# A change to a kernel

A Trainium2 kernel in raw Bass. Each change is traced through the code before it is run; then its result is given, and at the end why.

## The inputs

From the reference program:

~~~python
kernel_name = 'mk_adaln_d1_jaxref_r8_eb1c79'
~~~

The reference program's inputs, by name, type and shape:

~~~text
L0_attn_hidden_states: float32 [2, 512, 512]
L0_attn_Wq: float32 [4096, 512]
L0_attn_bq: float32 [4096]
L0_attn_Wk: float32 [1024, 512]
L0_attn_bk: float32 [1024]
L0_attn_Wv: float32 [1024, 512]
L0_attn_bv: float32 [1024]
L0_attn_Wo: float32 [512, 4096]
L0_attn_M: float32 [8, 128, 128]
L0_attn_z: float32 [8, 128]
L0_ffn_base_W: float32 [512, 512]
L0_ffn_base_b: float32 [512]
L0_ffn_router_W: float32 [15, 512]
L0_ffn_router_b: float32 [15]
L0_ffn_A: float32 [8, 16, 512]
L0_ffn_B: float32 [8, 512, 16]
L0_ffn_expert_map: int32 [15]
L0_c: float32 [2, 512]
L0_wmod: float32 [512, 3072]
~~~

## The kernel

This version passes the check below. Parts that the changes do not touch are left out, as marked.

~~~python
from contextlib import ExitStack
import concourse.bass as bass
from concourse import mybir
F32 = mybir.dt.float32
F32R = mybir.dt.float32r
I32 = mybir.dt.int32
ALU = mybir.AluOpType
ACT = mybir.ActivationFunctionType
AX = mybir.AxisListType
P = 128
B, S, HID = 2, 512, 512
HEADS, D = 8, 128
G = 4
KC = HID // P
TILES = B * S // P
TPB = TILES // B
UNITS = B * HEADS
E, R = 8, 16
NR = 2 * E - 1
ER = E * R
FW = HID + ER + NR + 1
FH = FW // 2
FB = HID - FH
EPS_DEN = 1e-6
EPS_LN = 1e-5
GATE_MIN = 0.25
# ... lines 27 to 35 stand in the diff
            return ctx.enter_context(nc.sbuf_tensor(name, shape, dt))
        def sem(name):
            return ctx.enter_context(nc.semaphore(name))
        x_sb = sb("x_sb", [P, TILES, HID])
        hn = sb("hn", [P, 2, HID])
        hfull = sb("hfull", [P, 2, HID])
        HT = sb("HT", [P, B, 2, KC, S], F32R)
        WQ = sb("WQ", [P, 2, HEADS, KC, D], F32R)
        sig, ql = [], []
        for b in range(B):
# ... lines 46 to 52 stand in the diff
        ident = sb("ident", [P, P])
        zcol = sb("zcol", [P, HEADS, 32])
        rfull = sb("rfull", [P, S])
        rrow = sb("rrow", [P, S], F32R)
        gates = sb("gates", [P, 2, B, HID])
        mrow = sb("mrow", [P, HID])
        et = sb("et", [P, 2, S])
        brow = sb("brow", [P, FW], F32R)
        pick = sb("pick", [P, HEADS], F32R)
        pick_b = sb("pick_b", [P, 2], F32R)
        msk = sb("msk", [P, 8])
# ... lines 64 to 68 left out
        mods = sb("mods", [P, 4, KC, B])
        stat = sb("stat", [P, TILES, 2, 6])
        mv = sb("mv", [P, 2, TILES, 2])
        rs = sb("rs", [P, 2, 6, TILES])
# ... lines 73 to 81 left out
        WQf = WQ[:, :, :, :, :].rearrange("p l h k d -> p (l h k d)")
        qhi = [HTf[:, 0, :].rearrange("p (h s) -> p h s", h=HEADS),
               WQf[:, 0:HEADS * S].rearrange("p (h s) -> p h s", h=HEADS)]
        h2 = HTf[:, 1, 0:2 * 2 * HID].rearrange("p (a l k t) -> p a l k t", a=2, l=2, k=KC)
        fhi = WQf[:, HEADS * S:HEADS * S + KC * FW].rearrange("p (k n) -> p k n", k=KC)
        flo3 = HTf[:, 1, 4 * HID:4 * HID + 3 * FW].rearrange("p (k n) -> p k n", k=3)
# ... lines 88 to 93 stand in the diff
        ps_main = [bank[0], bank[1]]
        ps_den = bank[2]
        ps_bc = [bank[3], bank[4]]
        ps_t = [bank[5], bank[6]]
        ps_h = bank[3:7]
        ps_mod = bank[7]
        ps_ffn = [[bank[5], bank[6]], [bank[3], bank[4]]]
        def mod_bank(i):
            return (ps_den if i == 1 else ps_mod)[:, :]
# ... lines 103 to 109 stand in the diff
        bias_in = sem("bias_in")
        const = sem("const")
        ec_ready, silu_ready = sem("ec_ready"), sem("silu_ready")
        setup = sem("setup")
        mask_ready, zcol_ready, brow_ready = sem("mask_ready"), sem("zcol_ready"), sem("brow_ready")
        mod_done, mrow_ready, modT_done, mods_ready = sem("mod_done"), sem("mrow_ready"), sem("modT_done"), sem("mods_ready")
        gate_done, gate_ready = sem("gate_done"), sem("gate_ready")
# ... lines 117 to 126 stand in the diff
        fr_done, f_done, rmax_ready, rexp_ready, route, hw_ready = sem("fr_done"), sem("f_done"), sem("rmax_ready"), sem("rexp_ready"), sem("route"), sem("hw_ready")
        hwT_done, hwh_ready, hwl_ready, l_done = sem("hwT_done"), sem("hwh_ready"), sem("hwl_ready"), sem("l_done")
        fg_ready, res_ready, out_in = sem("fg_ready"), sem("res_ready"), sem("out_in")
        block = ctx.enter_context(nc.Block())
        item = {name: i for i, name in enumerate(ITEMS)}
        def slot(name):
            return item[name] % RING
# ... lines 134 to 136 left out
        def _(sp):
            def released(name):
                i = int(name[-1]) if name != "lb" else 0
                if name.startswith("mod"):
# ... lines 141 to 149 stand in the diff
            def load(name):
                n = item[name]
                if n >= RING:
                    released(ITEMS[n - RING])
                dst = ring[:, n % RING, :]
                i = int(name[-1]) if name != "lb" else 0
                if name.startswith("mod"):
                    src = wmod_d[MODS[i][1]]
                elif name.startswith("wq"):
                    src = wq_d[i]
                elif name.startswith("wo"):
                    src = wo_d[i]
                elif name.startswith("fw"):
                    dst = dst[:, 0:2 * FW].rearrange("p (k n) -> p k n", k=2)[:, :, 0:FW - 1]
# ... lines 164 to 169 stand in the diff
                sp.dma_start(x_sb[:, t, :], x_d[t]).then_inc(x_in[t], 16)
            load("mod0")
            load("mod1")
            load("wq0")
            sp.dma_start(bqs[:, 0, :], bq_d).then_inc(bq_in, 16)
            sp.dma_start(zin[:, :], z_d).then_inc(z_in, 16)
            for t in range(TPB, TILES):
                sp.dma_start(x_sb[:, t, :], x_d[t]).then_inc(x_in[t], 16)
            load("wq1")
            sp.dma_start(mT[:, :, :], m_d).then_inc(m_in, 16)
# ... lines 180 to 187 left out
        def _(pool):
            pool.memset(sct[:, :, :], 0.0).then_inc(const, 1)
            pool.memset(ident[:, :], 0.0).then_inc(const, 1)
# ... lines 191 to 194 left out
            pool.memset(braw, 0.0).then_inc(const, 1)
            pool.wait_ge(const, 5)
            for p in (0, 32):
# ... lines 198 to 224 stand in the diff
            pool.memset(flo1[:, FW - 1:FW].bitcast(F32), 0.0).then_inc(const, 1)
            for i in range(2):
                landed(pool, f"fw{i}")
                src = ring[:, slot(f"fw{i}"), 0:2 * FW].rearrange("p (k n) -> p k n", k=2)[:, :, 0:FW - 1]
# ... lines 229 to 246 stand in the diff
                                      scale=mods[:, 2 * layer + 1, k, b:b + 1])
            def ln1_chunk(n):
# ... lines 249 to 256 stand in the diff
            def ln2_tile(t):
                n = TILES + t
                act.wait_ge(t_done, n + 1)
                act.wait_ge(mods_ready, 4)
                act.wait_ge(lo_ready, n - 1)
                if t >= 2:
                    act.wait_ge(f_done, t - 1)
                for k in range(KC):
                    ins = modulate(n, 1, t // TPB, k, hfull[:, n % 2, k * P:(k + 1) * P], ps_den[:, k * P:(k + 1) * P])
                ins.then_inc(full_ready, 1)
                act.wait_ge(full_ready, n + 1)
                act.activation(h2[:, t % 2, 0, :, :].rearrange("p k t -> p (k t)"), hfull[:, n % 2, :],
                               ACT.Copy).then_inc(hi_ready, 1)
            def exp_q(u):
                act.wait_ge(q_done, u + 1)
                if u == 0:
                    act.wait_ge(bq_ready, 1)
# ... lines 274 to 276 left out
                act.activation(et[:, u % 2, :], ps_main[u % 2][:, :], ACT.Relu, bias=bqs[:, 2, h:h + 1], scale=-1.0).then_inc(neg_ready, 1)
                act.wait_ge(neg_ready, u + 1)
                act.activation(et[:, u % 2, :], et[:, u % 2, :], ACT.Exp, scale=-1.0).then_inc(e_ready, 1)
            def q_hi(n):
                b, h = divmod(n, HEADS)
                if h == 0:
                    act.wait_ge(q_done, HEADS * (b + 1))
                act.wait_ge(qn_ready, n + 1)
# ... lines 285 to 319 stand in the diff
                    t = s - 2
                    act.wait_ge(rmax_ready, t + 1)
# ... lines 322 to 324 left out
        def _(dve):
            steps = [0]
            def step(ins):
                steps[0] += 1
                ins.then_inc(setup, 1)
                dve.wait_ge(setup, steps[0])
# ... lines 331 to 335 left out
            def stats(n, layer, t):
                dve.bn_stats(stat[:, t, layer, :], x_sb[:, t, :]).then_inc(st_ready, 1)
                dve.wait_ge(st_ready, 2 * n + 1)
                dve.bn_aggr(mv[:, layer, t, :], stat[:, t, layer, :]).then_inc(st_ready, 1)
            def rsqrt(n, layer, lo, hi):
# ... lines 341 to 345 left out
                for i in range(3):
                    if hi - lo == 1:
                        step(dve.scalar_tensor_tensor(out=t, in0=y, scalar=hv, in1=y, op0=ALU.mult, op1=ALU.mult))
                    else:
                        step(dve.tensor_tensor(t, y, y, ALU.mult))
                        step(dve.tensor_tensor(t, t, hv, ALU.mult))
                    ins = dve.scalar_tensor_tensor(out=y, in0=t, scalar=1.5, in1=y, op0=ALU.add, op1=ALU.mult)
                    if i < 2:
                        step(ins)
# ... lines 355 to 367 stand in the diff
                dve.wait_ge(wqh_ready, h + 1)
                src = ring[:, slot(f"wq{h // 4}"), :].rearrange("p (h n) -> p h n", h=4)[:, h % 4, :]
                hi, lo = (WQ[:, l, h, :, :].rearrange("p k d -> p (k d)") for l in range(2))
# ... lines 371 to 377 stand in the diff
                else:
                    step(dve.tensor_reduce(dst, src, AX.X, ALU.add))
                    dve.tensor_scalar(dst, dst, 1.0, None, ALU.add).then_inc(mods_ready, 1)
            def gate_finish(n):
                dve.wait_ge(gate_done, n + 1)
# ... lines 383 to 389 stand in the diff
                                         op1=ALU.mult).then_inc(gate_ready, 1)
            def sig_q(u):
                b, h = divmod(u, HEADS)
                dve.wait_ge(e_ready, u + 1)
                dve.scalar_tensor_tensor(out=sig[b][:, h, :], in0=ps_main[u % 2][:, :], scalar=bqs[:, 1, h:h + 1],
                                         in1=et[:, u % 2, :], op0=ALU.add, op1=ALU.max).then_inc(sig_ready, 1)
            def recip(b, half):
                cols = slice(half * S // 2, (half + 1) * S // 2)
                dve.wait_ge(den_done, 2 * b + 2)
                step(dve.tensor_scalar(rfull[:, cols], ps_den[:, cols], EPS_DEN, None, ALU.add))
                step(dve.reciprocal(rfull[:, cols], rfull[:, cols]))
                if half == 1:
                    if b == 1:
                        dve.wait_ge(bc_done, HEADS)
                    step(dve.tensor_scalar(rrow[:, :], rfull[:, :], 1.0, None, ALU.mult))
                    dve.scalar_tensor_tensor(out=rrow[:, :], in0=rrow[:, :].bitcast(F32), scalar=msk[:, 0:1],
                                             in1=rfull[:, :], op0=ALU.mult, op1=ALU.add).then_inc(rrow_ready, 1)
            def q_norm(n):
                b, h = divmod(n, HEADS)
                dve.wait_ge(bc_done, n + 1)
# ... lines 410 to 424 stand in the diff
            dve.wait_ge(st_ready, 2 * TPB)
            rsqrt(0, 0, 0, TPB)
            for t in range(TPB):
                apply(t, 0, t)
            dve.wait_ge(const, 3)
            idq = ident[:, :].rearrange("p (j i) -> p j i", j=4)
            for a in range(2):
                step(dve.tensor_tensor(pick[:, 4 * a:4 * a + 4], idq[:, :, a], idq[:, :, a + 2], ALU.add))
            step(dve.tensor_reduce(msk[:, 2:3], idq[:, :, 2:4], AX.XY, ALU.add))
            step(dve.tensor_scalar(msk[:, 0:1], msk[:, 2:3], -1.0, None, ALU.mult))
            step(dve.tensor_scalar(msk[:, 1:2], ident[:, 32:33], -1.0, None, ALU.mult))
# ... lines 436 to 517 stand in the diff
                dve.tensor_tensor(et[:, 0, :], ps_main[t % 2][:, :], gates[:, 0, b, :], ALU.mult).then_inc(og_ready, 1)
                dve.wait_ge(og_ready, t + 1)
                dve.tensor_tensor(x_sb[:, t, :], et[:, 0, :], x_sb[:, t, :], ALU.add).then_inc(x2_ready, 1)
# ... lines 521 to 525 left out
            def route_weights(t):
# ... lines 527 to 538 left out
                dve.tensor_tensor(hw.rearrange("p (e r) -> p e r", e=E),
                                  ps_ffn[t % 2][1][:, FB:FB + ER].rearrange("p (e r) -> p e r", e=E),
                                  w8s.unsqueeze(2).broadcast_to([P, E, R]), ALU.mult).then_inc(hw_ready, 1)
            def hw_lo(t):
                dve.wait_ge(hwh_ready, t + 1)
                dve.tensor_tensor(hwT[:, 1, :], ps_mod[:, 0:P], hwT[:, 0, :].bitcast(F32), ALU.subtract).then_inc(hwl_ready, 1)
            def ffn_out(t):
                b = t // TPB
                dve.wait_ge(l_done, t + 1)
                dve.tensor_tensor(et[:, 1, 0:FH], ps_ffn[t % 2][0][:, 0:FH], gates[:, 1, b, 0:FH], ALU.mult).then_inc(fg_ready, 1)
                dve.tensor_tensor(et[:, 1, FH:HID], ps_ffn[t % 2][1][:, 0:FB], gates[:, 1, b, FH:HID], ALU.mult).then_inc(fg_ready, 1)
# ... lines 550 to 561 stand in the diff
                    dve.wait_ge(st_ready, 2 * (TILES + s + 1))
                if 0 <= s - 3 < TILES:
                    hw_lo(s - 3)
# ... lines 565 to 590 stand in the diff
                                    skip_group_check=True)
                ins.then_inc(mod_done, 1)
            def mod_transpose(i):
                pe.wait_ge(mrow_ready, i + 1)
                for k in range(KC):
                    ins = pe.transpose(mod_bank(i)[:, k * P:(k + 1) * P], mod_row(i)[:, k * P:(k + 1) * P], ident[:, :])
                ins.then_inc(modT_done, 1)
            def gate_rows(n, i):
                pe.wait_ge(mrow_ready, i + 1)
# ... lines 600 to 607 stand in the diff
            def ln1_transpose(t):
                pe.wait_ge(hn_ready, t + 1)
                if t >= TPB:
                    pe.wait_ge(full_ready, KC)
# ... lines 612 to 618 stand in the diff
                pe.wait_ge(hn_ready, TILES + t + 1)
                if t == 0:
                    pe.wait_ge(rrow_ready, 2)
# ... lines 622 to 633 stand in the diff
                for k in range(KC):
                    if h == 0:
                        pe.wait_ge(lo_ready, KC * b + k + 1)
                    for w, a in ((0, 0), (0, 1), (1, 0)):
                        ins = pe.matmul(ps_main[u % 2][:, :], WQ[:, w, h, k, :], HT[:, b, a, k, :],
                                        start=(n == 0), stop=(n == 3 * KC - 1))
                        n += 1
                ins.then_inc(q_done, 1)
            def den(b, a):
                pe.wait_ge(sig_ready, HEADS * b + 4 * a + 4)
# ... lines 644 to 650 stand in the diff
                    ins = pe.matmul(ps_den[32 * j:32 * j + 32, :], zcol[:, 4 * a + j, :], sig[b][:, 4 * a + j, :],
                                    start=(a == 0), stop=(a == 1), skip_group_check=True)
                ins.then_inc(den_done, 1)
            def spread(n):
                b, h = divmod(n, HEADS)
                if h == 0:
                    pe.wait_ge(rrow_ready, b + 1)
                if n >= 2:
                    pe.wait_ge(qn_ready, n - 1)
                pe.matmul(ps_bc[n % 2][:, :], pick[:, h:h + 1].broadcast_to([P, P]), rrow[:, :], start=True,
                          stop=True).then_inc(bc_done, 1)
            def fold(h):
                pe.wait_ge(wos_ready, h + 1)
                if h == 0:
                    pe.wait_ge(m_in, 16)
# ... lines 666 to 672 stand in the diff
                if heads[0] == 0:
                    if t == 0:
                        pe.wait_ge(mwl_ready, HEADS)
# ... lines 676 to 687 stand in the diff
            def ffn(t):
                pe.wait_ge(lo_ready, TILES + t + 1)
                if t == 0:
                    pe.wait_ge(fwl_ready, KC)
                    pe.wait_ge(const, 8)
                if t == 1:
                    pe.wait_ge(qn_ready, UNITS)
# ... lines 695 to 698 left out
                for half in (1, 0):
                    dst = ps_ffn[t % 2][half][:, 0:FH]
                    cols = slice(half * FH, (half + 1) * FH)
                    pe.matmul(dst, pick_b[:, 0:1].broadcast_to([P, P]), brow[:, cols], start=True, stop=False)
                    for k in range(KC):
                        pe.matmul(dst, h2[:, t % 2, 0, k, :], fhi[:, k, cols], start=False, stop=False)
                        pe.matmul(dst, h2[:, t % 2, 0, k, :], flo(k)[:, cols], start=False, stop=False)
                        ins = pe.matmul(dst, h2[:, t % 2, 1, k, :], fhi[:, k, cols], start=False, stop=(k == KC - 1))
                    ins.then_inc(fr_done if half else f_done, 1)
# ... lines 708 to 714 stand in the diff
            def lora(t):
                pe.wait_ge(hwl_ready, t + 1)
                if t == 0:
                    pe.wait_ge(lbl_ready, 1)
                for dst, cols in ((ps_ffn[t % 2][0][:, 0:FH], slice(0, FH)), (ps_ffn[t % 2][1][:, 0:FB], slice(FH, HID))):
# ... lines 720 to 770 stand in the diff
                    ln2_transpose(s - 1)
                if 0 <= s - 3 < TILES:
# ... lines 773 to 812 left out
~~~

## The check

Each version is built for the chip and then run in the instruction-level simulator with its race detector on. The run must end, and the outputs must be finite and agree with the reference within bounds. A version can fail by a data race, a semaphore race, a deadlock, NaN or inf, wrong values, a read of memory that it has not written, or a refusal by the build. The simulator fills memory that was never written with NaN and refuses most reads of bytes that still belong to an earlier tile. The race detector takes semaphore waits and drains, with what follows from them, as order. Queue order serves between TensorE's matmuls and transposes, except in the row-tile case below; on another engine it does not order a compute instruction's write after an earlier compute instruction's read, whatever the distance. It also counts as data races, when nothing orders them, two engines on one PSUM bank and 32-partition quadrant, reads included; two matmuls from different row tiles of one tiling mode into one bank and quadrant; and two Pool instructions in which different Q7 cores both read or both write the same 16 partitions, the cores being counted from each operand's start partition. A wait on an engine's compute instruction covers its earlier compute instructions. Most reads of SBUF or PSUM bytes last written under another tensor's name are refused, padding included.

## Change 1, to the kernel above

~~~diff
--- before.py
+++ after.py
@@ -27,9 +27,11 @@
 SCALING = 2.0
 RING = 3
 SLOT = G * HID
-MODS = [("sa", 0), ("ca", 1), ("ga", 2), ("sb", 3), ("cb", 4), ("gb", 5)]
-ITEMS = ["mod0", "mod1", "wq0", "wq1", "mod2"] + [f"wo{h}" for h in range(HEADS)] \
-    + ["mod3", "mod4", "fw0", "fw1", "lb", "mod5"]
+MODS = [("sa", 0), ("ca", 1), ("ga", 2), ("gb", 5), ("sb", 3), ("cb", 4)]
+MOD_STEPS = {2: 2, 5: 3, 9: 4, 11: 5}
+FOLD_STEPS = {8: (0, 1), 9: (2,), 10: (3,), 11: (4,), 12: (5,), 13: (6,), 14: (7,)}
+ITEMS = ["mod0", "mod1", "wq0", "wq1", "mod2", "mod3", "wo0", "wo1", "wo2", "wo3", "mod4", "wo4", "wo5", "mod5",
+         "wo6", "wo7", "fw0", "fw1", "lb"]
 def build(nc, x_d, c_d, wmod_d, wq_d, bq_d, z_d, wo_d, m_d, fw_d, lb_d, bb_d, rb_d, map_d, out_d):
     with ExitStack() as ctx:
         def sb(name, shape, dt=F32):
@@ -46,7 +48,10 @@
             at = nc.sbuf_base
             sig.append(sb(f"sig{b}", [P, HEADS, S]))
             ql.append(nc.alloc_sbuf_tensor_at(f"ql{b}", [P, HEADS, S], F32R, offset=at))
-        MW = sb("MW", [P, 2, HEADS, HID], F32R)
+        MW_hi = sb("MW_hi", [P, HEADS, HID], F32R)
+        at = nc.sbuf_base
+        wosum = sb("wosum", [P, HEADS, HID])
+        MW = [MW_hi, nc.alloc_sbuf_tensor_at("MW_lo", [P, HEADS, HID], F32R, offset=at)]
         ring = sb("ring", [P, RING, SLOT])
         mT = sb("mT", [P, HEADS, D])
         lb_hi = sb("lb_hi", [P, HID], F32R)
@@ -88,6 +93,8 @@
         flo1 = WQf[:, HEADS * S + KC * FW:HEADS * S + (KC + 1) * FW]
         lbs = [lb_hi[:, :], WQf[:, HEADS * S + (KC + 1) * FW:HEADS * S + (KC + 1) * FW + HID]]
         braw = gates[:, 0, :, :].rearrange("p b n -> p (b n)")[:, 0:FW]
+        def ln_tile(n):
+            return et[:, n % 2, :] if n in (2, 3) else hn[:, n % 2, :]
         def flo(k):
             return flo3[:, k, :] if k < 3 else flo1
         bank = [ctx.enter_context(nc.psum_tensor(f"bank{i}", [P, 512], F32)) for i in range(8)]
@@ -103,7 +110,7 @@
         def mod_row(i):
             return (rfull if i == 1 else mrow)[:, :]
         def gate_bank(n):
-            return ps_den if n == 0 else ps_mod
+            return ps_mod if n % 2 else ps_den
         x_in = [sem(f"x_in{t}") for t in range(TILES)]
         ring_in = [sem(f"ring_in{s}") for s in range(RING)]
         c_in, z_in, bq_in, m_in, map_in = sem("c_in"), sem("z_in"), sem("bq_in"), sem("m_in"), sem("map_in")
@@ -117,10 +124,12 @@
         gate_tmp = sem("gate_tmp")
         st_ready, newton = sem("st_ready"), sem("newton")
         hn_ready, t_done, full_ready, hi_ready, lo_ready = sem("hn_ready"), sem("t_done"), sem("full_ready"), sem("hi_ready"), sem("lo_ready")
-        wqh_ready, wql_ready = sem("wqh_ready"), sem("wql_ready")
+        wq_first = sem("wq_first")
+        wqh_ready, wql_ready, wql_pool = sem("wqh_ready"), sem("wql_ready"), sem("wql_pool")
         q_done, neg_ready, e_ready, bq_ready, sig_ready = sem("q_done"), sem("neg_ready"), sem("e_ready"), sem("bq_ready"), sem("sig_ready")
         den_done, r_ready, rrow_ready = sem("den_done"), sem("r_ready"), sem("rrow_ready")
-        bc_done, qn_ready, qh_act, qh_pool, ql_ready = sem("bc_done"), sem("qn_ready"), sem("qh_act"), sem("qh_pool"), sem("ql_ready")
+        bc_done, qn_ready, qh_act, qh_pool = sem("bc_done"), sem("qn_ready"), sem("qh_act"), sem("qh_pool")
+        ql_ready, ql_pool = sem("ql_ready"), sem("ql_pool")
         woa_ready, wos_ready, mw_done, mwh_ready, mwl_ready = sem("woa_ready"), sem("wos_ready"), sem("mw_done"), sem("mwh_ready"), sem("mwl_ready")
         fwh_ready, fwl_ready, lbh_ready, lbl_ready = sem("fwh_ready"), sem("fwl_ready"), sem("lbh_ready"), sem("lbl_ready")
         o_done, og_ready, x2_ready = sem("o_done"), sem("og_ready"), sem("x2_ready")
@@ -141,9 +150,9 @@
                     sp.wait_ge(mod_done, i + 1)
                 elif name.startswith("wq"):
                     sp.wait_ge(wqh_ready, 4 * i + 4)
-                    sp.wait_ge(wql_ready, 4 * i + 4)
+                    sp.wait_ge(wql_pool if i else wql_ready, HEADS // 2)
                 elif name.startswith("wo"):
-                    sp.wait_ge(mw_done, i + 1)
+                    sp.wait_ge(wos_ready, i + 1)
                 elif name.startswith("fw"):
                     sp.wait_ge(fwh_ready, i + 1)
                     sp.wait_ge(fwl_ready, 2 * i + 2)
@@ -164,6 +173,9 @@
                     src = fw_d[:, 2 * i:2 * i + 2, :]
                 else:
                     dst, src = dst[:, 0:HID], lb_d
+                if name == "wq0":
+                    sp.dma_start(dst[:, 0:KC * D], src[:, 0:KC * D]).then_inc(wq_first, 16)
+                    dst, src = dst[:, KC * D:SLOT], src[:, KC * D:SLOT]
                 sp.dma_start(dst, src).then_inc(ring_in[n % RING], 16)
             sp.dma_start(cin[:, :, :], c_d).then_inc(c_in, 16)
             for t in range(TPB):
@@ -198,27 +210,41 @@
                 pool.dma_start(braw[p:p + 1, 0:HID], bb_d).then_inc(bias_in, 16)
                 pool.dma_start(braw[p:p + 1, HID + ER:HID + ER + NR], rb_d).then_inc(bias_in, 16)
             def wq_hi(h):
-                if h % 4 == 0:
+                if h == 0:
+                    pool.wait_ge(wq_first, 16)
+                elif h in (1, 4):
                     landed(pool, f"wq{h // 4}")
                 src = ring[:, slot(f"wq{h // 4}"), :].rearrange("p (h n) -> p h n", h=4)[:, h % 4, :]
                 pool.tensor_scalar(WQ[:, 0, h, :, :].rearrange("p k d -> p (k d)"), src, 1.0, 1.0,
                                    ALU.mult, ALU.mult).then_inc(wqh_ready, 1)
-            def q_hi(n):
+            def wq_lo(h):
+                pool.wait_ge(wqh_ready, h + 1)
+                src = ring[:, slot(f"wq{h // 4}"), :].rearrange("p (h n) -> p h n", h=4)[:, h % 4, :]
+                hi, lo = (WQ[:, l, h, :, :].rearrange("p k d -> p (k d)") for l in range(2))
+                pool.tensor_tensor(lo, src, hi.bitcast(F32), ALU.subtract).then_inc(wql_pool, 1)
+            def q_split(n):
                 b, h = divmod(n, HEADS)
                 if h == 1:
                     pool.wait_ge(q_done, HEADS * (b + 1))
                 pool.wait_ge(qn_ready, n + 1)
                 pool.tensor_scalar(qhi[b][:, h, :], sig[b][:, h, :], 1.0, 1.0, ALU.mult, ALU.mult).then_inc(qh_pool, 1)
-            def wo_add(h):
+                pool.wait_ge(qh_pool, n // 2 + 1)
+                pool.tensor_tensor(ql[b][:, h, :], sig[b][:, h, :], qhi[b][:, h, :].bitcast(F32),
+                                   ALU.subtract).then_inc(ql_pool, 1)
+            def wo_sum(h):
                 landed(pool, f"wo{h}")
                 w = ring[:, slot(f"wo{h}"), :]
                 pool.tensor_tensor(w[:, 0:2 * HID], w[:, 0:2 * HID], w[:, 2 * HID:4 * HID], ALU.add).then_inc(woa_ready, 1)
+                pool.wait_ge(woa_ready, h + 1)
+                pool.tensor_tensor(wosum[:, h, :], w[:, 0:HID], w[:, HID:2 * HID], ALU.add).then_inc(wos_ready, 1)
             for h in range(HEADS):
                 wq_hi(h)
+                if h >= HEADS // 2:
+                    wq_lo(h)
             for h in range(HEADS):
-                wo_add(h)
+                wo_sum(h)
             for n in range(1, HEADS, 2):
-                q_hi(n)
+                q_split(n)
             pool.wait_ge(q_done, UNITS)
             pool.memset(fhi[:, :, FW - 1:FW].bitcast(F32), 0.0).then_inc(const, 1)
             pool.memset(flo3[:, :, FW - 1:FW].bitcast(F32), 0.0).then_inc(const, 1)
@@ -229,18 +255,25 @@
                 pool.tensor_scalar(fhi[:, 2 * i:2 * i + 2, 0:FW - 1], src, 1.0, 1.0, ALU.mult, ALU.mult).then_inc(fwh_ready, 1)
             landed(pool, "lb")
             pool.tensor_scalar(lbs[0], ring[:, slot("lb"), 0:HID], 1.0, 1.0, ALU.mult, ALU.mult).then_inc(lbh_ready, 1)
+            for k in range(KC):
+                pool.wait_ge(fwh_ready, k // 2 + 1)
+                raw = ring[:, slot(f"fw{k // 2}"), 0:2 * FW].rearrange("p (k n) -> p k n", k=2)[:, k % 2, 0:FW - 1]
+                pool.tensor_tensor(flo(k)[:, 0:FW - 1], raw, fhi[:, k, 0:FW - 1].bitcast(F32),
+                                   ALU.subtract).then_inc(fwl_ready, 1)
+            pool.wait_ge(lbh_ready, 1)
+            pool.tensor_tensor(lbs[1], ring[:, slot("lb"), 0:HID], lbs[0].bitcast(F32), ALU.subtract).then_inc(lbl_ready, 1)
             for n in range(HEADS + 1, UNITS, 2):
-                q_hi(n)
+                q_split(n)
         @block.scalar
         def _(act):
             act.wait_ge(c_in, 16)
             act.activation(ce[:, 0, :, :], cin[:, :, :], ACT.Exp, scale=-1.0).then_inc(ec_ready, 1)
             def mod_evac(i):
                 act.wait_ge(mod_done, i + 1)
-                if i in (2, 4, 5):
-                    act.wait_ge(modT_done, {2: 1, 4: 3, 5: 4}[i])
-                if i == 3:
-                    act.wait_ge(gate_done, B)
+                if i in (2, 5):
+                    act.wait_ge(modT_done, {2: 1, 5: 3}[i])
+                if i in (3, 4):
+                    act.wait_ge(gate_done, {3: B, 4: 2 * B}[i])
                 act.activation(mod_row(i), mod_bank(i), ACT.Copy).then_inc(mrow_ready, 1)
             def modulate(n, layer, b, k, dst, src):
                 return act.activation(dst, src, ACT.Identity, bias=mods[:, 2 * layer, k, b:b + 1],
@@ -249,8 +282,10 @@
                 b, k = divmod(n, KC)
                 act.wait_ge(t_done, TPB * (b + 1))
                 act.wait_ge(mods_ready, 2)
-                if n >= 2:
-                    act.wait_ge(lo_ready, n - 1)
+                if n < 2:
+                    modulate(n, 0, b, k, HT[:, b, 0, k, :], ps_h[k][:, :]).then_inc(hi_ready, 1)
+                    return
+                act.wait_ge(lo_ready, n - 1)
                 modulate(n, 0, b, k, hfull[:, n % 2, :], ps_h[k][:, :]).then_inc(full_ready, 1)
                 act.wait_ge(full_ready, n + 1)
                 act.activation(HT[:, b, 0, k, :], hfull[:, n % 2, :], ACT.Copy).then_inc(hi_ready, 1)
@@ -285,35 +320,33 @@
                 act.activation(qhi[b][:, h, :], sig[b][:, h, :], ACT.Copy).then_inc(qh_act, 1)
             def mw_hi(h):
                 act.wait_ge(mw_done, h + 1)
-                act.activation(MW[:, 0, h, :], ps_t[h % 2][:, :], ACT.Copy).then_inc(mwh_ready, 1)
+                act.activation(MW[0][:, h, :], ps_t[h % 2][:, :], ACT.Copy).then_inc(mwh_ready, 1)
             mod_evac(0)
             mod_evac(1)
             for n in range(KC):
                 ln1_chunk(n)
             for u in range(UNITS):
-                if u == 3:
-                    mod_evac(2)
-                if 6 <= u < 14:
-                    mw_hi(u - 6)
-                if u in (13, 15):
-                    mod_evac(3 + (u - 13) // 2)
+                if u in MOD_STEPS:
+                    mod_evac(MOD_STEPS[u])
+                for h in FOLD_STEPS.get(u - 1, ()):
+                    mw_hi(h)
                 exp_q(u)
-                if u in (2, 3):
-                    ln1_chunk(2 * u)
-                    ln1_chunk(2 * u + 1)
-                if u >= 12:
-                    q_hi(2 * (u - 12))
+                if u == 5:
+                    ln1_chunk(KC)
+                if 5 <= u < 8:
+                    ln1_chunk(u)
+                if 11 <= u < 15:
+                    q_hi(2 * (u - 11))
             for s in range(TILES + 3):
-                if s in (1, 2):
-                    q_hi(4 + 4 * s)
-                    q_hi(6 + 4 * s)
+                if s in (1, 2, 3):
+                    q_hi(6 + 2 * s)
+                if s == 3:
+                    q_hi(14)
                 if 0 <= s - 3 < TILES:
                     act.wait_ge(hwT_done, s - 2)
                     if s - 3 >= 1:
                         act.wait_ge(l_done, s - 3)
                     act.activation(hwT[:, 0, :], ps_mod[:, 0:P], ACT.Copy).then_inc(hwh_ready, 1)
-                if s == 1:
-                    mod_evac(5)
                 if 0 <= s - 1 < TILES:
                     ln2_tile(s - 1)
                 if 0 <= s - 2 < TILES:
@@ -355,13 +388,18 @@
                 ins.then_inc(newton, 1)
                 dve.wait_ge(newton, n + 1)
             def apply(n, layer, t):
-                if n >= 2:
+                if n >= TPB:
                     dve.wait_ge(t_done, n - 1)
-                dve.tensor_scalar(hn[:, n % 2, :], x_sb[:, t, :], mv[:, layer, t, 0:1], rs[:, layer, 2, t:t + 1],
+                dve.tensor_scalar(ln_tile(n), x_sb[:, t, :], mv[:, layer, t, 0:1], rs[:, layer, 2, t:t + 1],
                                   ALU.subtract, ALU.mult).then_inc(hn_ready, 1)
             def split_lo(n, dst):
                 dve.wait_ge(hi_ready, n + 1)
                 dve.tensor_tensor(dst[1], hfull[:, n % 2, :], dst[0].bitcast(F32), ALU.subtract).then_inc(lo_ready, 1)
+            def ln1_full(n):
+                dve.wait_ge(t_done, TPB)
+                dve.tensor_scalar(hfull[:, n, :], ps_h[n][:, :], mods[:, 1, n, 0:1], mods[:, 0, n, 0:1],
+                                  ALU.mult, ALU.add).then_inc(full_ready, 1)
+                dve.wait_ge(full_ready, n + 1)
             def ln1_lo(n):
                 split_lo(n, [HT[:, n // KC, l, n % KC, :] for l in range(2)])
             def wq_lo(h):
@@ -371,7 +409,7 @@
                 dve.tensor_tensor(lo, src, hi.bitcast(F32), ALU.subtract).then_inc(wql_ready, 1)
             def mod_finish(i, n):
                 dve.wait_ge(modT_done, n + 1)
-                src = mod_bank([0, 1, 3, 4][i]).rearrange("p (k q r) -> p k r q", k=KC, q=4)[:, :, 0:B, :]
+                src = mod_bank([0, 1, 4, 5][i]).rearrange("p (k q r) -> p k r q", k=KC, q=4)[:, :, 0:B, :]
                 dst = mods[:, i, :, :]
                 if i % 2 == 0:
                     dve.tensor_reduce(dst, src, AX.X, ALU.add).then_inc(mods_ready, 1)
@@ -383,7 +421,7 @@
                 src = gate_bank(n)
                 g, b = divmod(n, 2)
                 dst = gates[:, g, b, :]
-                tmp = et[:, 1, :] if g else rfull[:, :]
+                tmp = rfull[:, :]
                 step(dve.tensor_scalar(dst, src[:, :], 0.0, 0.5, ALU.is_ge, ALU.subtract))
                 step(dve.scalar_tensor_tensor(out=tmp, in0=src[:, :], scalar=4.0, in1=dst, op0=ALU.mult, op1=ALU.mult))
                 dve.scalar_tensor_tensor(out=dst, in0=tmp, scalar=2.0 * GATE_MIN, in1=dst, op0=ALU.max,
@@ -410,15 +448,11 @@
                 dve.tensor_tensor(sig[b][:, h, :], sig[b][:, h, :], ps_bc[n % 2][:, :], ALU.mult).then_inc(qn_ready, 1)
             def q_lo(n):
                 b, h = divmod(n, HEADS)
-                dve.wait_ge(qh_pool if h % 2 else qh_act, n // 2 + 1)
+                dve.wait_ge(qh_act, n // 2 + 1)
                 dve.tensor_tensor(ql[b][:, h, :], sig[b][:, h, :], qhi[b][:, h, :].bitcast(F32), ALU.subtract).then_inc(ql_ready, 1)
-            def wo_sum(h):
-                dve.wait_ge(woa_ready, h + 1)
-                w = ring[:, slot(f"wo{h}"), :]
-                dve.tensor_tensor(w[:, 0:HID], w[:, 0:HID], w[:, HID:2 * HID], ALU.add).then_inc(wos_ready, 1)
             def mw_lo(h):
                 dve.wait_ge(mwh_ready, h + 1)
-                dve.tensor_tensor(MW[:, 1, h, :], ps_t[h % 2][:, :], MW[:, 0, h, :].bitcast(F32), ALU.subtract).then_inc(mwl_ready, 1)
+                dve.tensor_tensor(MW[1][:, h, :], ps_t[h % 2][:, :], MW[0][:, h, :].bitcast(F32), ALU.subtract).then_inc(mwl_ready, 1)
             for t in range(TPB):
                 dve.wait_ge(x_in[t], 16)
                 stats(t, 0, t)
@@ -436,82 +470,71 @@
             for b in range(B):
                 step(dve.tensor_reduce(msk[:, 4 + b:5 + b], idq[:, :, b], AX.X, ALU.add))
             dve.tensor_tensor(pick_b[:, 0:1], ident[:, 0:1], ident[:, 32:33], ALU.add).then_inc(mask_ready, 1)
+            wq_lo(0)
             mod_finish(0, 0)
             mod_finish(1, 1)
-            wq_lo(0)
-            for n in range(KC):
+            dve.wait_ge(mods_ready, 2)
+            for n in range(2):
+                ln1_full(n)
                 ln1_lo(n)
+            ln1_lo(2)
             wq_lo(1)
+            ln1_lo(3)
+            wq_lo(2)
+            wq_lo(3)
             dve.wait_ge(bq_in, 16)
             step(dve.tensor_scalar(bqs[:, 1, :], bqs[:, 0, :], 1.0, None, ALU.add))
             dve.tensor_scalar(bqs[:, 2, :], bqs[:, 0, :], -1.0, None, ALU.mult).then_inc(bq_ready, 1)
-            for t in range(TPB, TILES):
-                dve.wait_ge(x_in[t], 16)
-                stats(t, 0, t)
-            wq_lo(2)
             for u in range(UNITS):
-                if u == 0:
+                for h in FOLD_STEPS.get(u - 1, ()):
+                    mw_lo(h)
+                if u in (10, 12):
+                    mod_finish(u // 2 - 3, u // 2 - 3)
+                if u in (9, 10):
+                    recip(0, u - 9)
+                if u in (0, 1):
+                    for t in (TPB + 2 * u, TPB + 2 * u + 1):
+                        dve.wait_ge(x_in[t], 16)
+                        stats(t, 0, t)
+                if u == 2:
                     dve.wait_ge(st_ready, 2 * TILES)
                     rsqrt(1, 0, TPB, TILES)
-                    apply(4, 0, 4)
-                    apply(5, 0, 5)
+                if u in (3, 4):
+                    apply(2 * u - 2, 0, 2 * u - 2)
+                    apply(2 * u - 1, 0, 2 * u - 1)
+                if u in (6, 7):
+                    gate_finish(u - 4)
+                if 11 <= u < 15:
+                    q_norm(2 * (u - 11))
+                    q_norm(2 * (u - 11) + 1)
+                if 12 <= u:
+                    q_lo(2 * (u - 12))
+                sig_q(u)
                 if u == 1:
-                    apply(6, 0, 6)
-                    apply(7, 0, 7)
-                if u in (4, 5):
-                    gate_finish(u - 4)
-                if 5 <= u < 13:
-                    wo_sum(u - 5)
-                if u == 14:
-                    mod_finish(2, 2)
-                if u >= 12:
-                    q_norm(2 * (u - 12))
-                    q_norm(2 * (u - 12) + 1)
-                sig_q(u)
-                if u == 0:
-                    wq_lo(3)
-                if u in (1, 2):
-                    wq_lo(2 + 2 * u)
-                    wq_lo(3 + 2 * u)
+                    dve.wait_ge(bias_in, 64)
+                    step(dve.tensor_scalar(brow[:, :], braw, 1.0, None, ALU.mult))
+                    dve.scalar_tensor_tensor(out=brow[:, :], in0=brow[:, :].bitcast(F32), scalar=msk[:, 1:2], in1=braw,
+                                             op0=ALU.mult, op1=ALU.add).then_inc(brow_ready, 1)
+                    dve.wait_ge(brow_ready, 1)
                 if u == 2:
                     dve.wait_ge(z_in, 16)
                     dve.wait_ge(const, 4)
                     for a in range(2):
                         dve.tensor_copy(zcol[:, 4 * a:4 * a + 4, a::2],
                                         zin[:, 4 * a:4 * a + 4].unsqueeze(2).broadcast_to([P, 4, 16])).then_inc(zcol_ready, 1)
-                    dve.wait_ge(bias_in, 64)
-                    step(dve.tensor_scalar(brow[:, :], braw, 1.0, None, ALU.mult))
-                    dve.scalar_tensor_tensor(out=brow[:, :], in0=brow[:, :].bitcast(F32), scalar=msk[:, 1:2], in1=braw,
-                                             op0=ALU.mult, op1=ALU.add).then_inc(brow_ready, 1)
-                    dve.wait_ge(brow_ready, 1)
-                if u in (2, 3):
-                    ln1_lo(2 * u)
-                    ln1_lo(2 * u + 1)
-                if u == 7:
+                if u in (3, 4):
+                    gate_finish(u - 3)
+                if u == 5:
+                    ln1_lo(KC)
+                if 5 <= u < 8:
+                    ln1_lo(u)
+                if u == 8:
                     dve.wait_ge(map_in, 16)
                     step(dve.tensor_copy(mapf[:, :], mapi[:, :]))
                     for e in range(E):
                         step(dve.tensor_scalar(oneh[:, e, :], mapf[:, :], float(e), None, ALU.is_equal))
-                if u in (9, 10):
-                    recip(0, u - 9)
-                if 6 <= u < 14:
-                    mw_lo(u - 6)
-                if u >= 13:
-                    q_lo(2 * (u - 13))
-                    q_lo(2 * (u - 13) + 1)
-            q_lo(6)
-            q_lo(7)
-            mod_finish(3, 3)
             recip(1, 0)
             recip(1, 1)
-            for i in range(2):
-                dve.wait_ge(fwh_ready, i + 1)
-                raw = ring[:, slot(f"fw{i}"), 0:2 * FW].rearrange("p (k n) -> p k n", k=2)
-                for k in range(2 * i, 2 * i + 2):
-                    dve.tensor_tensor(flo(k)[:, 0:FW - 1], raw[:, k % 2, 0:FW - 1], fhi[:, k, 0:FW - 1].bitcast(F32),
-                                      ALU.subtract).then_inc(fwl_ready, 1)
-            dve.wait_ge(lbh_ready, 1)
-            dve.tensor_tensor(lbs[1], ring[:, slot("lb"), 0:HID], lbs[0].bitcast(F32), ALU.subtract).then_inc(lbl_ready, 1)
             def attn_out(t):
                 b = t // TPB
                 dve.wait_ge(o_done, t + 1)
@@ -550,12 +573,9 @@
                 dve.wait_ge(fg_ready, 2 * t + 2)
                 dve.tensor_tensor(x_sb[:, t, :], et[:, 1, :], x_sb[:, t, :], ALU.add).then_inc(res_ready, 1)
             for s in range(TILES + 3):
-                if s in (1, 2):
-                    for n in (4 + 4 * s, 6 + 4 * s):
-                        q_norm(n)
-                        q_norm(n + 1)
-                        q_lo(n)
-                        q_lo(n + 1)
+                if s == 3:
+                    q_norm(14)
+                    q_norm(15)
                 if s < TILES:
                     attn_out(s)
                     stats(TILES + s, 1, s)
@@ -565,26 +585,31 @@
                 if s < TILES:
                     rsqrt(2 + s, 1, s, s + 1)
                     apply(TILES + s, 1, s)
+                if s < 3:
+                    q_norm(8 + 2 * s)
+                    q_norm(9 + 2 * s)
                 if 0 <= s - 1 < TILES:
                     split_lo(TILES + s - 1, [h2[:, (s - 1) % 2, l, :, :].rearrange("p k t -> p (k t)") for l in range(2)])
+                if s in (1, 2, 3):
+                    q_lo(6 + 2 * s)
+                if s == 3:
+                    q_lo(14)
                 if 0 <= s - 2 < TILES:
                     route_max(s - 2)
                 if 0 <= s - 3 < TILES:
                     ffn_out(s - 3)
                 if 0 <= s - 2 < TILES:
                     route_weights(s - 2)
-                if s in (1, 2):
-                    gate_finish(s + 1)
         @block.tensor
         def _(pe):
             def mod_rows(i):
                 landed(pe, f"mod{i}")
                 if i == 0:
                     pe.wait_ge(silu_ready, 1)
-                if i in (2, 4, 5):
-                    pe.wait_ge(mods_ready, {2: 1, 4: 3, 5: 4}[i])
-                if i == 3:
-                    pe.wait_ge(gate_ready, B)
+                if i in (2, 5):
+                    pe.wait_ge(mods_ready, {2: 1, 5: 3}[i])
+                if i in (3, 4):
+                    pe.wait_ge(gate_ready, {3: B, 4: 2 * B}[i])
                 w = ring[:, slot(f"mod{i}"), :].rearrange("p (k n) -> p k n", k=KC)
                 for k in range(KC):
                     ins = pe.matmul(mod_bank(i)[32 * k:32 * k + 32, :], sct[:, k, :], w[:, k, :], start=True, stop=True,
@@ -600,8 +625,6 @@
                 if n == 0:
                     pe.wait_ge(mask_ready, 1)
                     pe.wait_ge(mods_ready, 2)
-                if n == 3:
-                    pe.wait_ge(gate_ready, 3)
                 b = n % 2
                 pe.matmul(gate_bank(n)[:, :], msk[:, 4 + b:5 + b].broadcast_to([P, P]), mrow[:, :], start=True,
                           stop=True).then_inc(gate_done, 1)
@@ -612,7 +635,7 @@
                 if t == 0:
                     pe.wait_ge(const, 3)
                 for k in range(KC):
-                    ins = pe.transpose(ps_h[k][:, (t % TPB) * P:(t % TPB + 1) * P], hn[:, t % 2, k * P:(k + 1) * P],
+                    ins = pe.transpose(ps_h[k][:, (t % TPB) * P:(t % TPB + 1) * P], ln_tile(t)[:, k * P:(k + 1) * P],
                                        ident[:, :])
                 ins.then_inc(t_done, 1)
             def ln2_transpose(t):
@@ -622,12 +645,14 @@
                 else:
                     pe.wait_ge(full_ready, TILES + t)
                 for k in range(KC):
-                    ins = pe.transpose(ps_den[:, k * P:(k + 1) * P], hn[:, t % 2, k * P:(k + 1) * P], ident[:, :])
+                    ins = pe.transpose(ps_den[:, k * P:(k + 1) * P], ln_tile(TILES + t)[:, k * P:(k + 1) * P], ident[:, :])
                 ins.then_inc(t_done, 1)
             def query(u):
                 b, h = divmod(u, HEADS)
-                if b == 0:
+                if u < HEADS // 2:
                     pe.wait_ge(wql_ready, h + 1)
+                elif u < HEADS:
+                    pe.wait_ge(wql_pool, h - HEADS // 2 + 1)
                 if u >= 2:
                     pe.wait_ge(sig_ready, u - 1)
                 n = 0
@@ -644,7 +669,7 @@
                 if a == 0:
                     if b == 0:
                         pe.wait_ge(zcol_ready, 2)
-                        pe.wait_ge(gate_ready, 1)
+                        pe.wait_ge(gate_ready, 3)
                     else:
                         pe.wait_ge(rrow_ready, 1)
                 for j in range(4):
@@ -666,7 +691,7 @@
                     pe.wait_ge(full_ready, TILES)
                 if h >= 2:
                     pe.wait_ge(mwl_ready, h - 1)
-                pe.matmul(ps_t[h % 2][:, :], mT[:, h, :], ring[:, slot(f"wo{h}"), 0:HID], start=True,
+                pe.matmul(ps_t[h % 2][:, :], mT[:, h, :], wosum[:, h, :], start=True,
                           stop=True).then_inc(mw_done, 1)
             def project(t, heads):
                 b, tt = divmod(t, TPB)
@@ -676,12 +701,13 @@
                         pe.wait_ge(sig_ready, UNITS)
                     if t >= 2:
                         pe.wait_ge(og_ready, t - 1)
-                    pe.wait_ge(ql_ready, HEADS * (b + 1))
+                    pe.wait_ge(ql_ready, HEADS // 2 * (b + 1))
+                    pe.wait_ge(ql_pool, HEADS // 2 * (b + 1))
                 cols = slice(tt * P, (tt + 1) * P)
                 for h in heads:
                     for a, w in ((0, 0), (0, 1), (1, 0)):
                         lhs = (qhi if a == 0 else ql)[b][:, h, cols]
-                        ins = pe.matmul(ps_main[t % 2][:, :], lhs, MW[:, w, h, :],
+                        ins = pe.matmul(ps_main[t % 2][:, :], lhs, MW[w][:, h, :],
                                         start=(h == 0 and a == 0 and w == 0), stop=(h == HEADS - 1 and a == 1))
                 if heads[-1] == HEADS - 1:
                     ins.then_inc(o_done, 1)
@@ -708,7 +734,7 @@
             def hw_transpose(t):
                 pe.wait_ge(hw_ready, t + 1)
                 if t == 0:
-                    pe.wait_ge(gate_ready, 2 * B)
+                    pe.wait_ge(mods_ready, 4)
                 else:
                     pe.wait_ge(hwl_ready, t)
                 pe.transpose(ps_mod[:, 0:P], hw, ident[:, :]).then_inc(hwT_done, 1)
@@ -720,51 +746,46 @@
                     for a, w in ((0, 0), (0, 1), (1, 0)):
                         ins = pe.matmul(dst, hwT[:, a, :], lbs[w][:, cols], start=False, stop=True, skip_group_check=True)
                 ins.then_inc(l_done, 1)
+            mod_rows(0)
             for t in range(TPB):
                 ln1_transpose(t)
-            mod_rows(0)
             mod_rows(1)
             mod_transpose(0)
             mod_transpose(1)
             for u in range(UNITS):
                 query(u)
-                if u < 2:
-                    ln1_transpose(TPB + 2 * u)
-                    ln1_transpose(TPB + 2 * u + 1)
-                if u == 2:
-                    mod_rows(2)
-                if u == 3:
-                    gate_rows(0, 2)
-                    gate_rows(1, 2)
-                if 5 <= u < 13:
-                    fold(u - 5)
-                if u in (5, 8):
-                    den(0, (u - 5) // 3)
-                if 11 <= u < 15:
-                    spread(2 * (u - 11))
-                    spread(2 * (u - 11) + 1)
-                if u in (12, 14):
-                    mod_rows(3 + (u - 12) // 2)
+                if u in (2, 5):
+                    gate_rows(u // 3 * 2, u // 3 + 2)
+                    gate_rows(u // 3 * 2 + 1, u // 3 + 2)
+                if u + 1 in MOD_STEPS:
+                    mod_rows(MOD_STEPS[u + 1])
+                if u in (3, 4):
+                    ln1_transpose(2 * u - 2)
+                    ln1_transpose(2 * u - 1)
+                if u == 8:
+                    den(0, 0)
+                    den(0, 1)
+                for h in FOLD_STEPS.get(u, ()):
+                    fold(h)
+                if 10 <= u < 14:
+                    spread(2 * (u - 10))
+                    spread(2 * (u - 10) + 1)
+                if u in (9, 11):
+                    mod_transpose(u // 2)
                 if u == 13:
-                    mod_transpose(3)
                     den(1, 0)
-            mod_transpose(4)
             den(1, 1)
             first, last = range(0, HEADS // 2), range(HEADS // 2, HEADS)
             for s in range(TILES + 3):
                 if s < TILES:
                     project(s, first)
-                    if s in (1, 2):
-                        spread(6 + 4 * s)
-                        spread(7 + 4 * s)
+                    if s == 3:
+                        spread(14)
+                        spread(15)
                     project(s, last)
-                    if s < 2:
-                        spread(8 + 4 * s)
-                        spread(9 + 4 * s)
-                if s == 0:
-                    mod_rows(5)
-                if s in (1, 2):
-                    gate_rows(s + 1, 5)
+                    if s < 3:
+                        spread(8 + 2 * s)
+                        spread(9 + 2 * s)
                 if s == TILES:
                     ffn(s - 2)
                 if 0 <= s - 1 < TILES:
~~~

### Trace

1. The diff, in order.
 - Constants: `MODS` and `ITEMS` are reordered; `MOD_STEPS` and `FOLD_STEPS` are new. This changes the contents of the three ring slots.
 - `MW` becomes `MW_hi` plus `wosum`, with `MW_lo` aliased over `wosum`.
 - `ln_tile` puts LN tiles 2 and 3 in `et`.
 - `gate_bank` alternates bank 2 and bank 7.
 - Semaphores `wq_first`, `wql_pool`, `ql_pool` are added.
 - SP: release waits change, and the `wq0` load is split in two.
 - Pool: takes `wq_lo` 4..7, odd q splits, the whole of `wo_sum`, and the `fw`/`lb` low parts.
 - ACT: `mod_evac` waits change. `ln1_chunk(0)` and `(1)` write `HT` straight from `ps_h[k]`, without `full_ready`.
 - DVE: `apply` wait changes; `ln1_full` is new (reads `ps_h[n]`, writes `hfull[:, n]`, increments `full_ready`); the step schedule moves.
 - PE: waits and schedule move; `fold` reads `wosum`; `project` waits on `ql_ready` and `ql_pool`.

2. Ring slots with `RING = 3`: mod0 0, mod1 1, wq0 2, wq1 0, mod2 1, mod3 2, wo0 0, wo1 1, wo2 2, wo3 0, mod4 1, wo4 2, wo5 0, mod5 1, wo6 2, wo7 0, fw0 1, fw1 2, lb 0. Does a load overwrite live data? mod3 replaces wq0 and waits `wqh_ready` 4 and `wql_ready` 4, the latter counting DVE's `wq_lo(0..3)`. wo0 replaces wq1 and waits `wqh_ready` 8 and `wql_pool` 4, Pool's four. wo3 replaces wo0 after `wos_ready` 1, and `fold` now reads `wosum` rather than the ring. These are closed by `sp.wait_ge(wos_ready, i + 1)`.

3. Split `wq0`: the first 512 columns increment `wq_first`, and the rest increment `ring_in[2]` by 16. Head 0 waits `wq_first` 16; head 1 calls `landed`, whose body is left out. The slot still gets exactly one 16-increment for this item, so its counts do not shift.

4. Space for `MW`: before, 2 x 8 x 512 x 4 = 32768 bytes per partition. Now `MW_hi` takes 16384 and `wosum` 16384, with `MW_lo` over the latter. No growth. Is `wosum[h]` still wanted when `MW[1][:, h, :]` is written? `mw_lo(h)` waits `mwh_ready` h+1, ACT's `mw_hi(h)` waits `mw_done` h+1, and `fold(h)` increments that after reading `wosum[:, h, :]`. The write is ordered, and `project` reads bytes last written as `MW_lo`.

5. LN tiles: tiles 0 and 1 use `hn`, tiles 2 and 3 use `et[0]` and `et[1]`. `apply(4)` waits `t_done` 3 over tile 0's buffer; `apply(6)` waits `t_done` 5 over tile 4's; `apply(8)` waits 7 over tile 6's. ACT's first `et` write, in `exp_q(0)`, comes after `act.wait_ge(t_done, TPB * (b + 1))` = 4 in `ln1_chunk(0)`. These close.

6. First LN1 chunks, ACT side. After `mod_evac(1)` the queue runs `ln1_chunk(0)`: wait `t_done` 4, wait `mods_ready` 2, then `modulate(n, 0, b, k, HT[:, b, 0, k, :], ps_h[k][:, :])` with k = 0. `ps_h = bank[3:7]`, so this reads bank 3, all four quadrants, 512 columns. `ln1_chunk(1)` reads bank 4 in the same way with no further wait.

7. First LN1 chunks, DVE side. After `mod_finish(1, 1)` comes `dve.wait_ge(mods_ready, 2)`, then `ln1_full(0)`: `dve.wait_ge(t_done, TPB)` and `dve.tensor_scalar(hfull[:, n, :], ps_h[n][:, :], ...)`. That reads bank 3 in all four quadrants too.

8. Does anything order the two reads of bank 3? ACT's `hi_ready` increment is waited for only in `split_lo(0)`, after `ln1_full(0)` has been issued and waited on through `full_ready`. In the other direction, `ln1_chunk(0)` returns before any `full_ready` or `lo_ready` wait. Both engines are released by the same pair, `t_done` 4 and `mods_ready` 2. Neither read precedes the other by any chain. The Trainium skill's PSUM page states that ScalarE reading beside VectorE reading on one bank and quadrant raises `PSUM_COLLISION`, with wrong data for the readers. The stated check counts reads too. The old code had only ACT reading `ps_h` here, with DVE subtracting from `hfull`. This suspicion does not close: it is a bank conflict on every schedule, in the happens-before sense.

9. Bank 4: `ln1_chunk(1)` may follow at once on ACT, while `ln1_full(1)` on DVE follows `ln1_lo(0)`, which waits `hi_ready` 1. That wait covers chunk 0 only. Chunk 1 is not covered until `hi_ready` 2 in `ln1_lo(1)`, after `ln1_full(1)` has read bank 4. The same fault occurs again.

10. `full_ready` now has two incrementing engines. `ln1_full(1)` increments and waits for 2. ACT's `ln1_chunk(2)` needs only `lo_ready` 1, given by `ln1_lo(0)`, and then increments `full_ready`. The value 2 can be `ln1_full(0)` plus chunk 2 while `ln1_full(1)` is in flight; `split_lo(1)` would then read `hfull[:, 1, :]` early. This is a semaphore race, but it needs `lo_ready` 1 first, so it lies after step 8's pair. ACT's own wait for 3 at chunk 2 needs all three increments and is sound.

11. Early waits for a stall. PE runs `mod_rows(0)`, four transposes, `mod_rows(1)`, two mod transposes and `query(0)`. `wq_lo(0)` now precedes `mod_finish(0, 0)` on DVE and waits `wqh_ready` 1, which Pool gives after `wq_first`; the DMA is third in ring order and needs no release. `mod_rows(3)` at PE u = 4 waits `gate_ready` 2: DVE gives it after `sig_q(3)` and `sig_q(4)`, whose queries are already issued. `ln1_transpose(4)` waits `full_ready` 4, which two DVE and two ACT increments give. No cycle appears before the finding.

12. Operands: Pool's new `tensor_tensor` calls touch only SBUF (`ring`, `WQ`, `wosum`, `sig`, `qhi`, `ql`, `fhi`, `flo`, `lbs`), so the PSUM ban does not bite. `ln1_full` has one PSUM tensor input and two `[P, 1]` scalars from `mods`, both float32, which is legal for VectorE. Nothing is found for the build to refuse.

13. Weighing: step 8 is met first, immediately after `mods_ready` reaches 2, and no schedule adds an order. Step 9 repeats it and step 10 is a later, separate semaphore race. The forecast is a data race between ScalarE's `ln1_chunk(0)` and VectorE's `ln1_full(0)` on PSUM bank 3, with the `full_ready` semaphore race as the main alternative first report.

Verdict before the run: it fails with a data race (chance of passing: 4 in 100).

### Result

The version failed with a data race.

~~~text
PsumBankConflict: PSUM bank conflict (core 0): DVE READ(bank3) and the earlier Activation READ(bank3) both use PSUM bank 3, partitions 0-31, and nothing orders them: the earlier instruction is Activation instruction #4 and engine DVE is only synchronized with Activation instructions through #3.
Prior Instruction I-253 : ACT Activation wait:S[mods_ready]>=2 out=[dt.float32r@HT_set:[[8192, 128], [1, 512]]] in=[dt.float32@bank3_set:[[512, 128], [1, 512]], dt.float32@mods_set:[[32, 128], [1, 1]], dt.float32@mods_set+8:[[32, 128], [1, 1]], 0] func=ActivationFunctionType.Identity  update:S[hi_ready]++1
Current Instruction I-617 : DVE TensorScalarPtr wait:S[t_done]>=4 out=[dt.float32@hfull_set:[[1024, 128], [1, 512]]] in=[dt.float32@bank3_set:[[512, 128], [1, 512]], dt.float32@mods_set+8:[[32, 128], [1, 1]], dt.float32@mods_set:[[32, 128], [1, 1]]] op0=AluOpType.mult reverse0=False op1=AluOpType.add reverse1=False apply_transpose=False is_tensor_scalar_addr=False is_scalar_tensor_tensor=False is_tensor_tensor_scan=False negate_second_output=False  update:S[full_ready]++1
~~~

## Trying a fix

Steps 8, 9 and 10 hold. I-253 is `ln1_chunk(0)` and I-617 is `ln1_full(0)`, both on bank 3; VectorE is synchronized only through Activation #3, while the read is #4. VectorE must wait for `hi_ready` before each bank read, and `lo_ready` 1 must follow its `full_ready` 2 wait.

~~~diff
--- before.py
+++ after.py
@@ -397,4 +397,5 @@
                 dve.tensor_tensor(dst[1], hfull[:, n % 2, :], dst[0].bitcast(F32), ALU.subtract).then_inc(lo_ready, 1)
             def ln1_full(n):
+                dve.wait_ge(hi_ready, n + 1)
                 dve.wait_ge(t_done, TPB)
                 dve.tensor_scalar(hfull[:, n, :], ps_h[n][:, :], mods[:, 1, n, 0:1], mods[:, 0, n, 0:1],
@@ -477,4 +478,5 @@
             for n in range(2):
                 ln1_full(n)
+            for n in range(2):
                 ln1_lo(n)
             ln1_lo(2)
~~~

`hi_ready` 1 and 2 now put ScalarE's reads of banks 3 and 4 before VectorE's. ScalarE issues both without waiting for VectorE, so no cycle arises. Chunk 2 needs `lo_ready` 1, which now follows the wait for `full_ready` 2, so its increment is safe. Both `hfull` halves stay live until their subtractions. PE still sees four increments. The remaining risk is a later fault in the large schedule move, though its printed waits recount cleanly. Chance of passing: 84 in 100.

The patched version passed the check.

The pass confirms the two edits together; neither was run alone, and the patched version was not run on a chip. It cures the fault and gives up any overlap of the two engines' reads of one bank; the first subtraction now also follows chunk 1. Against the `full_ready` race alone, a separate semaphore for VectorE's increments, with the waits on `full_ready` recounted, would also serve; the bank reads would still need an order. One phrase is wrong: "without waiting for VectorE". Both chunks wait for `mods_ready` 2, which VectorE raises, but before its bank reads.

## Why change 1 failed

The deciding rule is that two engines may not use one PSUM bank and quadrant unordered, reads included. The check and the Trainium skill's PSUM page both give it. Before the change only ACT read `ps_h` for these chunks, and DVE subtracted from `hfull`.

A chip would be exposed as well: the skill page measured `PSUM_COLLISION` for such reads, mostly with wrong data. Whether these two reads overlap in time on a chip was not run.

The trace in hindsight. Step 8 decided the run. Step 9's repeat on bank 4 and step 10's early `full_ready` 2 follow from the code but were not reported, since the run stopped at bank 3. The patched version closes both: each `ln1_full(n)` waits for `hi_ready` n+1, and both calls end before `ln1_lo(0)` raises the `lo_ready` that chunk 2 needs. VectorE and ScalarE still both increment `full_ready`. The last sentence of step 2 holds for wo3 only: the `wos_ready` wait closes its reload, while those of mod3 and wo0 rest on the `wqh_ready`, `wql_ready` and `wql_pool` waits that the step names.

To carry over. When a second engine starts recomputing a value straight from a PSUM bank that another engine still reads, look for a wait, or a chain of waits, that orders the two reads wherever they share a quadrant; shared waits on the producer do not order them. Also check whether the new increment gives an existing semaphore a second incrementing engine, and whether an increment that a wait does not count can arrive before those that it does.
